# A change to a kernel

A Trainium2 kernel in raw Bass. Each change is traced through the code before it is run; then its result is given, and at the end why.

## The inputs

From the reference program:

~~~python
kernel_name = 'mk_adaln_d1_jaxref_r8_f9248b'
_drawn_inputs = setup_inputs
def setup_inputs(seed: int=0):
    np.random.seed(seed)
    _w = jnp.asarray
    def _L0_attn_setup():
        import jax, jax.numpy as jnp
        import numpy as np
        D_MODEL, D_QKV, N_HEADS = (128, 64, 16)
        key = jax.random.key(seed)
        k_x, k_qkv, k_out = jax.random.split(key, 3)
        X = jax.random.normal(k_x, (2, 256, D_MODEL), dtype=jnp.float32)
        W_qkv = jax.random.normal(k_qkv, (D_MODEL, 3 * D_QKV * N_HEADS), dtype=jnp.float32) * D_MODEL ** (-0.5)
        W_out = jax.random.normal(k_out, (D_QKV * N_HEADS, D_MODEL), dtype=jnp.float32) * (D_QKV * N_HEADS) ** (-0.5)
        return {'X': X, 'W_qkv': W_qkv, 'W_out': W_out}
    _L0_attn_in = _L0_attn_setup()
    def _L0_ffn_setup():
        import jax, jax.numpy as jnp
        import numpy as np
        E = 8
        TOP_K = 2
        DIM = 128
        HID = 256
        key = jax.random.key(seed)
        k1, k2, k3, k4, k5 = jax.random.split(key, 5)
        s = 0.02
        x = jax.random.normal(k1, (2, 256, DIM), dtype=jnp.float32)
        Wg = jax.random.normal(k2, (DIM, E), dtype=jnp.float32) * s
        W1 = jax.random.normal(k3, (E, DIM, HID), dtype=jnp.float32) * s
        W2 = jax.random.normal(k4, (E, DIM, HID), dtype=jnp.float32) * s
        W3 = jax.random.normal(k5, (E, HID, DIM), dtype=jnp.float32) * s
        return {'x': x, 'Wg': Wg, 'W1': W1, 'W2': W2, 'W3': W3}
    _L0_ffn_in = _L0_ffn_setup()
    _L0_c = _w((lambda *s: np.random.randn(*s).astype(np.float32) * 0.05)(1, 128))
    _L0_wmod = _w((lambda *s: np.random.randn(*s).astype(np.float32) * 0.05)(128, 6 * 128) * 128 ** (-0.5))
    _d = {'L0_attn_X': _L0_attn_in['X'], 'L0_attn_W_qkv': _L0_attn_in['W_qkv'], 'L0_attn_W_out': _L0_attn_in['W_out'], 'L0_ffn_Wg': _L0_ffn_in['Wg'], 'L0_ffn_W1': _L0_ffn_in['W1'], 'L0_ffn_W2': _L0_ffn_in['W2'], 'L0_ffn_W3': _L0_ffn_in['W3'], 'L0_c': _L0_c, 'L0_wmod': _L0_wmod}
    _x0 = _d['L0_attn_X']
    _d['L0_attn_X'] = jax.random.normal(jax.random.fold_in(jax.random.key(seed), 1), (1, 2048, 128), dtype=_x0.dtype)
    del _x0
    return _d
def setup_inputs(seed=0):
    import zlib
    import numpy as np
    out = dict(_drawn_inputs(seed))
    spreads = {}
    factors = {'L0_ffn_Wg': 8.0, 'L0_ffn_W1': 8.0, 'L0_ffn_W2': 8.0, 'L0_ffn_W3': 8.0}
    for name, (base, spread) in spreads.items():
        noise = np.random.default_rng([zlib.crc32(name.encode()), seed]).standard_normal(out[name].shape)
        drawn = base * np.exp(spread * noise) if base else spread * noise
        out[name] = jnp.asarray(drawn.astype(out[name].dtype))
    for name, factor in factors.items():
        out[name] = (out[name] * factor).astype(out[name].dtype)
    return out
~~~

## The kernel

This version passes the check below. Parts that the changes do not touch are left out, as marked.

~~~python
from contextlib import ExitStack
import concourse.bass as bass
from concourse import mybir
F32 = mybir.dt.float32
F32R = mybir.dt.float32r
ALU = mybir.AluOpType
ACT = mybir.ActivationFunctionType
AX_X = mybir.AxisListType.X
P = 128
BANK = 512
HEADS = 16
DH = 64
EPS = 1e-5
NEVER = -3.0e38
# ... lines 15 to 17 left out
POOL_PER_HALF = max(POOL_ADDS.values())
PT_RING = 4
RING = 3
NCHUNK = 4
KT = 16
STEPS = 2 * KT
# ... lines 24 to 29 stand in the diff
assert sum(MAX_BLOCKS) == MAX_FILLS and len(MAX_BLOCKS) == STEPS
def aux_work(t, prepare, prior, prior_odd):
    kt = t % KT
    work = []
    if prepare and t in PROJ_AT:
        work.append(("project", PROJ_AT.index(t)))
    if kt == DEN_AT and prior:
        work.append(("sums", 0))
    if kt == OUT_AT and prior and prior_odd:
        work += [("output", 0), ("output", 1)]
    if prepare:
        done = sum(MAX_BLOCKS[:t])
        work += [("maximum", m) for m in range(done, done + MAX_BLOCKS[t])]
    if prepare and t == TURN_AT:
        work.append(("turn", 0))
    return work
def layer(nc, X, W_qkv, W_out, Wg, W1, W2, W3, C, Wmod, out):
    tokens, D = X.shape[1], X.shape[2]
    E, _, HID = W1.shape
    TT = tokens // P
    HH = HID // P
    PAIRS = HEADS // 2
    assert D == P and tokens == NCHUNK * BANK and HEADS * DH == W_out.shape[0] and HH == 2 and TT == KT
    FILLS_MOD, FILLS_LN = 1, TT // 4
    FILLS_PREP = NCHUNK + MAX_FILLS + 1
    def head_work(i, par, t):
# ... lines 56 to 62 stand in the diff
    def turn_fills(i):
# ... lines 64 to 70 stand in the diff
            return ctx.enter_context(nc.sbuf_tensor(name, shape, dt))
        def sem(name):
            return ctx.enter_context(nc.semaphore(name))
        x = sb("x", [P, TT, D])
        hT = sb("hT", [P, tokens])
# ... lines 76 to 85 left out
        attn = sb("attn", [P, NCHUNK, BANK])
# ... lines 87 to 89 left out
        wo_pair = sb("wo_pair", [P, 2, D])
        wmod = sb("wmod", [P, 6 * D])
        den = wmod[:, 0:BANK]
        ident = sb("ident", [P, P])
        ones = sb("ones", [P, P])
        silu_c = sb("silu_c", [P, 4])
        c_wide = sb("c_wide", [P, P])
        mods = sb("mods", [P, 8])
        modt = sb("modt", [P, 8])
        gb_row = sb("gb_row", [P, D])
        gb_tmp = sb("gb_tmp", [P, 2 * D])
        rank = sb("rank", [P, TT, E])
        stats = sb("stats", [P, TT, 6])
        mv = sb("mv", [P, TT, 2])
        rstd, var, std = sb("rstd", [P, TT]), sb("var", [P, TT]), sb("std", [P, TT])
        xn = sb("xn", [P, 4, D])
# ... lines 106 to 108 left out
        score = ctx.enter_context(nc.psum_tensor("score", [P, RING, BANK], F32))
        out_acc = ctx.enter_context(nc.psum_tensor("out_acc", [P, 2, BANK], F32))
        aux = ctx.enter_context(nc.psum_tensor("aux", [P, RING, BANK], F32))
        flat = v_all[:, :, :].rearrange("p h n -> p (h n)")
        w1_sb = flat[:, 0:2048].rearrange("p (e n) -> p e n", e=E)
        w2_sb = flat[:, 2048:4096].rearrange("p (e n) -> p e n", e=E)
        w3_sb = flat[:, 4096:6144].rearrange("p (e n) -> p e n", e=E * HH)
        w3_raw = flat[:, 6144:8192].rearrange("p (e n) -> p e n", e=E * HH)
        up = flat[:, 8192:10240].rearrange("p (b h n) -> p b h n", b=2, h=HH)
        silu_g = flat[:, 10240:11264].rearrange("p (b n) -> p b n", b=2)
        moe = flat[:, 11264:11776].rearrange("p (t n) -> p t n", t=4)
        wg_sb = flat[:, 11776:11784]
        lg = flat[:, 11800:11928].rearrange("p (t e) -> p t e", e=E)
        lg2 = flat[:, 11928:12056].rearrange("p (t e) -> p t e", e=E)
        key = flat[:, 12056:12184].rearrange("p (t e) -> p t e", e=E)
        hot1 = flat[:, 12184:12312].rearrange("p (t e) -> p t e", e=E)
        hot2 = flat[:, 12312:12440].rearrange("p (t e) -> p t e", e=E)
# ... lines 126 to 131 stand in the diff
        consts = sem("consts")
        exp_c = sem("exp_c")
        silu_c_ok = sem("silu_c_ok")
        var_ok = sem("var_ok")
        std_ok = sem("std_ok")
        tile_ok = sem("tile_ok")
        fill = sem("fill")
        freed = sem("freed")
# ... lines 140 to 150 left out
        normed = sem("normed")
        logits_ok = sem("logits_ok")
        exp_ok = sem("exp_ok")
        weights_ok = sem("weights_ok")
        chunk_ok = sem("chunk_ok")
# ... lines 156 to 160 left out
        stored = sem("stored")
# ... lines 162 to 164 left out
        def pair_loop(eng, body):
            body(0)
            with eng.Fori(1, PAIRS - 1) as i:
                body(i)
# ... lines 169 to 176 stand in the diff
            return isinstance(i, int) and i == PAIRS - 1
        @block.sync
        def _(sp):
            sp.dma_start(silu_c[:, 0:1], C.rearrange("a d -> d a")).then_inc(modulation_in, 16)
# ... lines 181 to 183 left out
            for n in range(2):
                sp.dma_start(w_head[n][:, :], W_qkv[:, 3 * DH * n:3 * DH * n + 2 * DH]).then_inc(w_head_in[n], 16)
# ... lines 186 to 188 left out
            sp.wait_ge(v_ok, 2 * TT)
            sp.dma_start(v_h[0][:, :, :].rearrange("p k d -> p (k d)"), v_all[:, 0, :]).then_inc(v_in, 16)
            sp.wait_ge(freed, PROLOGUE)
            max_row(0)
            def body(i):
                k, moved = 0, turn_fills(i)
                for par in range(2):
                    nxt = 1 - par
                    if not is_last(i):
                        sp.wait_ge(freed, k + moved)
# ... lines 199 to 240 left out
            def body(i):
                for half in range(4):
                    done = POOL_PER_HALF * (4 * i + half)
                    for kt in sorted(POOL_ADDS)[1:]:
                        pool.wait_ge(expd, 128 * i + 32 * half + 2 * kt + 2)
                        if not (is_first(i) and half == 0 and kt == 1):
                            pool.wait_ge(pool_sum, done + POOL_ADDS[kt] - 1)
                        if kt > 1:
                            pool.tensor_tensor(sum_pool[:, :], sum_pool[:, :], probs[:, kt % PT_RING, :], ALU.add
                                               ).then_inc(pool_sum, 1)
                            continue
                        if not (is_first(i) and half == 0):
                            pool.wait_ge(sums_ok, 4 * i + half)
                        pool.tensor_tensor(sum_pool[:, :], probs[:, 0, :], probs[:, 1, :], ALU.add
                                           ).then_inc(pool_sum, 1)
            pair_loop(pool, body)
        @block.scalar
        def _(act):
# ... lines 259 to 262 left out
            def high_parts(n, c, k, moved):
# ... lines 264 to 268 left out
                act.copy(khl[n][0:DH, cols], aux[DH:P, k % RING, :]).then_inc(high_ok, 1)
            for c in range(NCHUNK):
                high_parts(0, c, FILLS_MOD + FILLS_LN + c, 0)
            for n in range(2 * TT):
                t, g = divmod(n, 2)
                act.wait_ge(v_fill, n + 1)
                act.copy(v_all[:, 8 * g:8 * g + 8, DH * t:DH * (t + 1)],
                         score[:, n % RING, :].rearrange("p (h d) -> p h d", d=DH)).then_inc(v_ok, 1)
            def slot_free(i, half, kt):
                if is_first(i) and half == 0 and kt < PT_RING:
                    return
                act.wait_ge(pv_ok, 64 * i + 16 * half + kt - PT_RING + 1)
# ... lines 281 to 285 left out
            def body(i):
                k, moved = 0, turn_fills(i)
                for par in range(2):
                    for t in range(STEPS):
                        for c in range(2):
                            act.wait_ge(scored, 128 * i + 64 * par + 2 * t + c + 1)
                            if c == 0:
                                slot_free(i, 2 * par + t // KT, t % KT)
                            act.activation(probs[:, t % PT_RING, BANK * c:BANK * (c + 1)],
                                           score[:, (par + 2 * t + c) % RING, :], ACT.Exp, scale=DH ** -0.5
                                           ).then_inc(expd, 1)
                        for what, n in head_work(i, par, t):
# ... lines 298 to 314 stand in the diff
            did = [0]
            def link(ins):
# ... lines 317 to 349 stand in the diff
                link(dve.tensor_scalar(size, size, TOP, None, ALU.max))
                link(dve.scalar_tensor_tensor(out=gate, in0=tmp, scalar=-1.0, in1=size, op0=ALU.add, op1=ALU.mult))
            for n in range(2):
                dve.memset(kh1[n][DH:DH + 1, :].bitcast(F32), 1.0)
            dve.wait_ge(exp_c, 1)
            link(dve.tensor_scalar_add(silu_c[:, 2:3], silu_c[:, 1:2], 1.0))
            link(dve.reciprocal(silu_c[:, 3:4], silu_c[:, 2:3]))
            link(dve.tensor_tensor(silu_c[:, 1:2], silu_c[:, 0:1], silu_c[:, 3:4], ALU.mult))
# ... lines 358 to 364 stand in the diff
            dve.wait_ge(freed, 1)
            dve.tensor_scalar_add(mods[:, 1:2], mods[:, 1:2], 1.0)
            dve.tensor_scalar_add(mods[:, 4:5], mods[:, 4:5], 1.0)
# ... lines 368 to 374 stand in the diff
                cols = slice(c * BANK, (c + 1) * BANK)
                dve.wait_ge(high_ok, chunks)
                dve.tensor_tensor(qlm[n][0:DH, cols], aux[0:DH, k % RING, :], qhh[n][0:DH, cols].bitcast(F32),
                                  ALU.subtract)
                dve.tensor_tensor(khl[n][DH:P, cols], aux[DH:P, k % RING, :], khl[n][0:DH, cols].bitcast(F32),
                                  ALU.subtract).then_inc(freed, 1)
            def block_max(m, k, moved):
                tile, c = divmod(m, NCHUNK)
                dve.wait_ge(fill, k + moved + 1)
                dve.tensor_reduce(max4[:, tile, c:c + 1], aux[:, k % RING, :], AX_X, ALU.max).then_inc(freed, 1)
                if m == MAX_FILLS - 1:
                    dve.wait_ge(freed, k + moved + 1)
                    dve.tensor_reduce(maxq[:, :], max4[:, :, :], AX_X, ALU.max).then_inc(max_ok, 1)
            def negative_rows(k, moved, heads):
                dve.wait_ge(fill, k + moved + 1)
                if heads is not None:
                    dve.wait_ge(row_in, 16 * heads)
                dve.tensor_scalar(neg_max[:, :], aux[0:KT, k % RING, 0:P], -1.0, None, ALU.mult).then_inc(freed, 1)
# ... lines 393 to 399 left out
            def add_step(i, half, kt):
                n = len(DVE_KTS) * (4 * i + half) + DVE_KTS.index(kt)
                dve.wait_ge(expd, 128 * i + 32 * half + 2 * kt + 2)
                if kt == DVE_KTS[0]:
                    if not (is_first(i) and half == 0):
                        dve.wait_ge(sums_ok, 4 * i + half)
                    dve.tensor_copy(sum_dve[:, :], probs[:, kt % PT_RING, :]).then_inc(dve_sum, 1)
                else:
                    dve.wait_ge(dve_sum, n)
                    dve.tensor_tensor(sum_dve[:, :], sum_dve[:, :], probs[:, kt % PT_RING, :], ALU.add
                                      ).then_inc(dve_sum, 1)
            def add_pool(halves):
# ... lines 412 to 420 stand in the diff
                    if part == 0:
                        dve.wait_ge(freed, taken)
                    cols = slice(part * P, (part + 1) * P)
                    dve.reciprocal(rden[:, cols], den[:, cols]).then_inc(inverted, 1)
                elif part == 4:
                    dve.wait_ge(inverted, 4 * halves)
                    dve.wait_ge(pv_ok, 16 * halves)
                    lower = 2 * f + 1 if odd else 2 * f
                    dve.tensor_tensor(attn[0:DH, lower, :], out_acc[0:DH, f, :], rden[0:DH, :], ALU.mult)
                else:
# ... lines 431 to 440 stand in the diff
                    for t in range(STEPS):
                        half, kt = 2 * par + t // KT, t % KT
                        prior = not (is_first(i) and half == 0)
                        if kt - 1 in DVE_KTS:
# ... lines 445 to 449 left out
                                add_step(i - 1, 3, KT - 1)
                        if kt == 1 and prior:
                            add_pool(4 * i + half)
                        for what, n in head_work(i, par, t):
# ... lines 454 to 526 stand in the diff
                        dve.wait_ge(moe_ok, E * j + e)
                    for t in range(4):
                        ins = dve.scalar_tensor_tensor(out=moe[:, t, :], in0=out_acc[:, e % 2, P * t:P * (t + 1)],
                                                       scalar=comb_j[:, t, e:e + 1], in1=moe[:, t, :],
                                                       op0=ALU.mult, op1=ALU.add)
                    ins.then_inc(moe_ok, 1)
                for b in range(E * HH):
                    e, h = divmod(b, HH)
                    dve.wait_ge(silu_ok, E * HH * j + b + 1)
                    if e >= 2:
# ... lines 537 to 542 stand in the diff
            chunk_loop(dve, combine)
        @block.tensor
        def _(pe):
            pe.wait_ge(modulation_in, 32)
            pe.wait_ge(silu_c_ok, 1)
            for n in range(6):
                pe.matmul(aux[:, 0, n:n + 1], wmod[:, n * D:(n + 1) * D], silu_c[:, 1:2], start=True, stop=True)
            pe.matmul(aux[:, 0, P:2 * P], c_wide[:, :], wmod[:, 5 * D:6 * D], start=True, stop=True).then_inc(fill, 1)
            def bank_free(k, moved=0):
                if k >= RING:
                    pe.wait_ge(freed, k + moved - RING + 1)
                elif k == 0:
                    pe.wait_ge(freed, moved)
            def turn_tiles(k, ready, tile):
                for q in range(TT // 4):
                    bank_free(k)
                    for t in range(4):
                        pe.wait_ge(tile_ok, ready(4 * q + t))
                        mm = pe.transpose(aux[:, k % RING, P * t:P * (t + 1)], tile(4 * q + t), ident[:, :])
                    mm.then_inc(fill, 1)
                    k += 1
            pe.wait_ge(consts, 3 + E)
# ... lines 565 to 568 left out
            pe.wait_ge(freed, k)
# ... lines 570 to 588 left out
            def turn_maxima(k, moved, heads):
                bank_free(k, moved)
                pe.wait_ge(max_ok, heads)
                pe.transpose(aux[0:KT, k % RING, 0:P], maxq[:, :], ident[:, :]).then_inc(fill, 1)
# ... lines 593 to 602 left out
            def scores(i, par, t, c):
# ... lines 604 to 606 left out
                if is_first(i) and n < 2:
                    pe.wait_ge(v_ok, 2 * TT - 1 + n)
                if t == 0 and c == 0:
                    pe.wait_ge(row_in, 16 * (2 * i + par + 1))
                if n >= RING:
                    pe.wait_ge(expd, 128 * i + n - RING + 1)
                elif n < 2 and not is_first(i):
                    pe.wait_ge(expd, 128 * i + n - 1)
                cols = slice(BANK * (2 * f + c), BANK * (2 * f + c + 1))
                o = score[:, n % RING, :]
                pe.matmul(o, khl[par][:, keys], qhh[par][:, cols], start=True, stop=False)
                pe.matmul(o, kh1[par][:, keys], qlm[par][:, cols], start=False, stop=True).then_inc(scored, 1)
            def values(i, par, t):
                f, kt = divmod(t, KT)
# ... lines 621 to 623 left out
                if kt == 0 and not (is_first(i) and par == 0):
                    pe.wait_ge(normed, 4 * i + 2 * par + f - 1)
                for c in range(2):
                    mm = pe.matmul(out_acc[DH * c:DH * (c + 1), f, :], v_h[par][:, kt, :],
# ... lines 628 to 647 stand in the diff
                    if n == 0:
# ... lines 649 to 661 stand in the diff
                    for t in range(STEPS):
                        work = head_work(i, par, t)
                        scores(i, par, t, 0)
                        for what, n in work[0:1]:
                            auxiliary(i, par, t, what, n, k, moved)
                        scores(i, par, t, 1)
                        for what, n in work[1:2]:
                            auxiliary(i, par, t, what, n, k + 1, moved)
                        if t > 0:
                            values(i, par, t - 1)
                        elif par == 1:
                            values(i, 0, STEPS - 1)
                        elif not is_first(i):
                            values(i - 1, 1, STEPS - 1)
                        for m, (what, n) in enumerate(work[2:]):
                            auxiliary(i, par, t, what, n, k + 2 + m, moved)
# ... lines 678 to 704 stand in the diff
                        for h in range(HH):
                            mm = pe.matmul(out_acc[:, e % 2, P * t:P * (t + 1)], up[:, e % 2, h, P * t:P * (t + 1)],
                                           w3_sb[:, HH * e + h, :], start=(h == 0), stop=(h == HH - 1))
                    mm.then_inc(down_ok, 1)
                for b in range(E * HH):
                    e, h = divmod(b, HH)
                    if not (is_first(j) and b < 2):
                        pe.wait_ge(up_ok, E * HH * j + b - 1)
                    for o, w in ((score, w1_sb), (aux, w2_sb)):
# ... lines 714 to 719 stand in the diff
            chunk_loop(pe, experts)
INPUTS = ["L0_attn_X", "L0_attn_W_qkv", "L0_attn_W_out", "L0_ffn_Wg", "L0_ffn_W1", "L0_ffn_W2", "L0_ffn_W3",
          "L0_c", "L0_wmod"]
# ... lines 723 to 739 left out
~~~

## The check

Each version is built for the chip and then run in the instruction-level simulator with its race detector on. The run must end, and the outputs must be finite and agree with the reference within bounds. A version can fail by a data race, a semaphore race, a deadlock, NaN or inf, wrong values, a read of memory that it has not written, or a refusal by the build. The simulator fills memory that was never written with NaN and refuses most reads of bytes that still belong to an earlier tile.

## Change 1, to the kernel above

~~~diff
--- before.py
+++ after.py
@@ -24,6 +24,8 @@
 DEN_AT = 3
 OUT_AT = 11
 PROJ_AT = (0, 2, 5, 7)
+LAST_OUT_AT = 8
+BACK_AT, NORM_AT, TURNED_AT, LOGITS_AT = 25, 28, 29, 30
 TURN_AT = 30
 MAX_FILLS = 4 * KT
 MAX_BLOCKS = (0,) * 9 + (3, 4, 2, 3, 4, 4, 4) + (2, 2, 4, 3, 3, 3, 3, 3, 3, 3, 3, 3, 3, 2, 0, 0)
@@ -56,7 +58,11 @@
         begins = isinstance(i, int) and i == 0
         ends = isinstance(i, int) and i == PAIRS - 1
         half = 2 * par + t // KT
-        return aux_work(t, not (ends and par == 1), not (begins and half == 0), half in (0, 3))
+        work = aux_work(t, not (ends and par == 1), not (begins and half == 0), half in (0, 3) and not (ends and half == 3))
+        if ends and par == 1:
+            work += {KT + LAST_OUT_AT: [("output", 0), ("output", 1)], BACK_AT: [("back", 0), ("back", 1)],
+                     TURNED_AT: [("turned", 0), ("turned", 1)], LOGITS_AT: [("logits", 0)]}.get(t, [])
+        return work
     FILLS_FIRST = sum(len(head_work(0, par, t)) for par in range(2) for t in range(STEPS))
     FILLS_TURN = sum(len(head_work(1, par, t)) for par in range(2) for t in range(STEPS))
     PROLOGUE = FILLS_MOD + FILLS_LN + FILLS_PREP
@@ -64,7 +70,8 @@
         if isinstance(i, int) and i == 0:
             return PROLOGUE
         return PROLOGUE + FILLS_FIRST - FILLS_TURN + FILLS_TURN * i
-    LAST = PAIRS * FILLS_TURN + PROLOGUE + FILLS_FIRST - FILLS_TURN - FILLS_PREP
+    LAST = turn_fills(PAIRS - 1) + sum(len(head_work(PAIRS - 1, par, t)) for par in range(2) for t in range(STEPS))
+    HALF_TILES = TT // 2
     ctx = ExitStack()
     with ctx:
         def sb(name, shape, dt=F32):
@@ -126,6 +133,11 @@
         comb = flat[:, 12440:12568].rearrange("p (t e) -> p t e", e=E)
         comb_j = flat[:, 12696:12728].rearrange("p (t e) -> p t e", e=E)
         top1, top2, pick, dlt, wt1, wt2 = (flat[:, 12728 + TT * n:12728 + TT * (n + 1)] for n in range(6))
+        xn2 = flat[:, 12840:12840 + HALF_TILES * D].rearrange("p (t n) -> p t n", n=D)
+        def ring_fill(k, moved):
+            return aux[:, k % RING, :], k + moved - RING + 1 if k >= RING else moved, k + moved + 1
+        def late_fill(k):
+            return (aux, score)[k % 2][:, 2, :], LAST + max(k - 1, 0), LAST + k + 1
         modulation_in, x_in, w_qkv_in = sem("modulation_in"), sem("x_in"), sem("w_qkv_in")
         w_head_in = [sem("w_head_in0"), sem("w_head_in1")]
         v_in, wo_in, row_in, ffn_in = sem("v_in"), sem("wo_in"), sem("row_in"), sem("ffn_in")
@@ -169,8 +181,11 @@
             body(PAIRS - 1)
         def chunk_loop(eng, body):
             body(0)
-            with eng.Fori(1, NCHUNK) as j:
+            body(1)
+            with eng.Fori(2, NCHUNK) as j:
                 body(j)
+        def is_number(j, block_number, n):
+            return isinstance(j, int) and block_number == n
         def is_first(i):
             return isinstance(i, int) and i == 0
         def is_last(i):
@@ -298,17 +313,28 @@
                             if what == "project":
                                 high_parts(1 - par, n, k, moved)
                             k += 1
+                        if is_last(i) and par == 1 and t == NORM_AT - 1:
+                            root(0)
+            def root(f):
+                tiles = slice(HALF_TILES * f, HALF_TILES * (f + 1))
+                act.wait_ge(var_ok, 2 + f)
+                act.sqrt(std[:, tiles], var[:, tiles]).then_inc(std_ok, 1)
+            def exp_logits(f):
+                tiles = slice(HALF_TILES * f, HALF_TILES * (f + 1))
+                act.wait_ge(logits_ok, 1 + f)
+                act.activation(wt2[:, tiles], dlt[:, tiles], ACT.Exp).then_inc(exp_ok, 1)
             pair_loop(act, body)
-            act.wait_ge(var_ok, 2)
-            act.sqrt(std[:, :], var[:, :]).then_inc(std_ok, 1)
-            act.wait_ge(logits_ok, 1)
-            act.activation(wt2[:, :], dlt[:, :], ACT.Exp).then_inc(exp_ok, 1)
+            exp_logits(0)
             def gates(j):
                 for b in range(E * HH):
                     act.wait_ge(hg_ok, E * HH * j + b + 1)
                     if not (is_first(j) and b < 2):
                         act.wait_ge(up_ok, E * HH * j + b - 1)
                     act.activation(silu_g[:, b % 2, :], score[:, b % 2, :], ACT.Silu).then_inc(silu_ok, 1)
+                    if is_number(j, E * HH * j + b, 15):
+                        root(1)
+                    if is_number(j, E * HH * j + b, 24):
+                        exp_logits(1)
             chunk_loop(act, gates)
         @block.vector
         def _(dve):
@@ -317,33 +343,30 @@
                 did[0] += 1
                 ins.then_inc(dve_did, 1)
                 dve.wait_ge(dve_did, did[0])
-            def normalise(t):
-                dve.tensor_scalar(xn[:, t % 4, :], x[:, t, :], mv[:, t, 0:1], rstd[:, t:t + 1],
+            def normalise(t, to):
+                dve.tensor_scalar(to, x[:, t, :], mv[:, t, 0:1], rstd[:, t:t + 1],
                                   ALU.subtract, ALU.mult).then_inc(tile_ok, 1)
-            def statistics(n):
-                for t in range(TT - 1):
+            def variances(t0, t1):
+                for t in range(t0, t1 - 1):
                     dve.bn_stats(stats[:, t, :], x[:, t, :])
-                link(dve.bn_stats(stats[:, TT - 1, :], x[:, TT - 1, :]))
-                for t in range(TT - 1):
+                link(dve.bn_stats(stats[:, t1 - 1, :], x[:, t1 - 1, :]))
+                for t in range(t0, t1 - 1):
                     dve.bn_aggr(mv[:, t, :], stats[:, t, :])
-                link(dve.bn_aggr(mv[:, TT - 1, :], stats[:, TT - 1, :]))
-                dve.tensor_scalar_add(var[:, :], mv[:, :, 1], EPS).then_inc(var_ok, 1)
+                link(dve.bn_aggr(mv[:, t1 - 1, :], stats[:, t1 - 1, :]))
+                dve.tensor_scalar_add(var[:, t0:t1], mv[:, t0:t1, 1], EPS).then_inc(var_ok, 1)
+            def inverse_roots(t0, t1, n):
+                r, s, v = (a[:, t0:t1] for a in (rstd, std, var))
                 dve.wait_ge(std_ok, n)
-                link(dve.reciprocal(rstd[:, :], std[:, :]))
-                link(dve.tensor_tensor(std[:, :], rstd[:, :], rstd[:, :], ALU.mult))
-                link(dve.tensor_tensor(std[:, :], std[:, :], var[:, :], ALU.mult))
-                link(dve.tensor_scalar(std[:, :], std[:, :], -0.5, 1.5, ALU.mult, ALU.add))
-                link(dve.tensor_tensor(rstd[:, :], rstd[:, :], std[:, :], ALU.mult))
-                for t in range(4):
-                    normalise(t)
-            def modulated(k, shift, scale):
-                for q in range(TT // 4):
-                    dve.wait_ge(fill, k + q + 1)
-                    dve.tensor_scalar(hT[:, q * BANK:(q + 1) * BANK], aux[:, (k + q) % RING, :],
-                                      mods[:, scale:scale + 1], mods[:, shift:shift + 1],
-                                      ALU.mult, ALU.add).then_inc(freed, 1)
-                    for t in range(4 * (q + 1), min(4 * (q + 2), TT)):
-                        normalise(t)
+                link(dve.reciprocal(r, s))
+                link(dve.tensor_tensor(s, r, r, ALU.mult))
+                link(dve.tensor_tensor(s, s, v, ALU.mult))
+                link(dve.tensor_scalar(s, s, -0.5, 1.5, ALU.mult, ALU.add))
+                link(dve.tensor_tensor(r, r, s, ALU.mult))
+            def modulate(c, place, shift, scale):
+                bank, _, filled = place
+                dve.wait_ge(fill, filled)
+                dve.tensor_scalar(hT[:, c * BANK:(c + 1) * BANK], bank, mods[:, scale:scale + 1],
+                                  mods[:, shift:shift + 1], ALU.mult, ALU.add).then_inc(freed, 1)
             def floor_gate(gate, tmp, size):
                 link(dve.scalar_tensor_tensor(out=size, in0=gate, scalar=-1.0, in1=gate, op0=ALU.mult, op1=ALU.max))
                 link(dve.tensor_scalar(tmp, gate, 0.0, 2.0, ALU.is_ge, ALU.mult))
@@ -358,7 +381,10 @@
             dve.wait_ge(consts, 1)
             dve.tensor_scalar(c_wide[:, :], ones[:, :], silu_c[:, 1:2], None, ALU.mult).then_inc(silu_c_ok, 1)
             dve.wait_ge(x_in, 16)
-            statistics(1)
+            variances(0, TT)
+            inverse_roots(0, TT, 1)
+            for t in range(4):
+                normalise(t, xn[:, t, :])
             dve.wait_ge(fill, 1)
             dve.tensor_copy(mods[:, 0:5], aux[:, 0, 0:5])
             dve.tensor_copy(gb_row[:, :], aux[:, 0, P:2 * P]).then_inc(freed, 1)
@@ -368,7 +394,10 @@
             floor_gate(mods[:, 2:3], modt[:, 0:1], modt[:, 1:2])
             floor_gate(gb_row[:, :], gb_tmp[:, 0:D], gb_tmp[:, D:2 * D])
             k = FILLS_MOD
-            modulated(k, 0, 1)
+            for q in range(NCHUNK):
+                modulate(q, ring_fill(k + q, 0), 0, 1)
+                for t in range(4 * (q + 1), min(4 * (q + 2), TT)):
+                    normalise(t, xn[:, t % 4, :])
             k += FILLS_LN
             dve.memset(y[:, :], 0.0)
             def split(n, c, k, chunks):
@@ -412,9 +441,10 @@
                 dve.wait_ge(pool_sum, POOL_PER_HALF * halves)
                 dve.wait_ge(dve_sum, len(DVE_KTS) * halves)
                 dve.tensor_tensor(sum_dve[:, :], sum_dve[:, :], sum_pool[:, :], ALU.add).then_inc(sums_ok, 1)
-            def take_sums(k, moved):
-                dve.wait_ge(fill, k + moved + 1)
-                dve.tensor_copy(den, aux[:, k % RING, :]).then_inc(freed, 1)
+            def take_sums(place):
+                bank, _, filled = place
+                dve.wait_ge(fill, filled)
+                dve.tensor_copy(den, bank).then_inc(freed, 1)
             def divide(halves, half, part, taken):
                 odd, f = divmod(half, 2)
                 if part < 4:
@@ -431,10 +461,68 @@
                     upper = 2 * f if odd else 2 * f + 1
                     dve.tensor_tensor(attn[DH:P, upper, :], out_acc[DH:P, f, :], rden[DH:P, :], ALU.mult
                                       ).then_inc(normed, 1)
-            def add_output(c, k, moved):
+            def add_output(c, place):
+                bank, _, filled = place
                 cols = slice(c * BANK, (c + 1) * BANK)
-                dve.wait_ge(fill, k + moved + 1)
-                dve.tensor_tensor(y[:, cols], y[:, cols], aux[:, k % RING, :], ALU.add).then_inc(freed, 1)
+                dve.wait_ge(fill, filled)
+                dve.tensor_tensor(y[:, cols], y[:, cols], bank, ALU.add).then_inc(freed, 1)
+            def gate_output(f, done):
+                dve.wait_ge(freed, done)
+                for c in (2 * f, 2 * f + 1):
+                    cols = slice(c * BANK, (c + 1) * BANK)
+                    dve.tensor_scalar(y[:, cols], y[:, cols], mods[:, 2:3], None, ALU.mult).then_inc(tile_ok, 1)
+            def residual(c, place):
+                bank, _, filled = place
+                dve.wait_ge(fill, filled)
+                rows = x[:, 4 * c:4 * c + 4, :].rearrange("p t c -> p (t c)")
+                dve.tensor_tensor(rows, rows, bank, ALU.add).then_inc(freed, 1)
+            def second_variances(f, done):
+                dve.wait_ge(freed, done)
+                variances(HALF_TILES * f, HALF_TILES * (f + 1))
+            def second_norm(f, n0, n1):
+                if n0 == 0:
+                    inverse_roots(HALF_TILES * f, HALF_TILES * (f + 1), 2 + f)
+                for n in range(n0, n1):
+                    normalise(HALF_TILES * f + n, xn2[:, n, :])
+            def scale_w3():
+                dve.wait_ge(ffn_in, 64)
+                dve.tensor_tensor(w3_sb, w3_raw, gb_row[:, :].rearrange("p (o n) -> p o n", o=1)
+                                  .to_broadcast([P, E * HH, D]), ALU.mult).then_inc(weights_ok, 1)
+            def wide(column):
+                return column.rearrange("p (t o) -> p t o", o=1).to_broadcast([P, HALF_TILES, E])
+            def choose(f, logits, top, hot):
+                tiles = slice(HALF_TILES * f, HALF_TILES * (f + 1))
+                link(dve.tensor_reduce(top[:, tiles], logits[:, tiles, :], AX_X, ALU.max))
+                link(dve.tensor_tensor(key[:, tiles, :], logits[:, tiles, :], wide(top[:, tiles]), ALU.is_equal))
+                link(dve.tensor_tensor(key[:, tiles, :], key[:, tiles, :], rank[:, tiles, :], ALU.mult))
+                link(dve.tensor_reduce(pick[:, tiles], key[:, tiles, :], AX_X, ALU.max))
+                link(dve.tensor_tensor(hot[:, tiles, :], rank[:, tiles, :], wide(pick[:, tiles]), ALU.is_equal))
+            def choose_first(f, place):
+                bank, _, filled = place
+                tiles = slice(HALF_TILES * f, HALF_TILES * (f + 1))
+                dve.wait_ge(fill, filled)
+                dve.tensor_copy(lg[:, tiles, :].rearrange("p t e -> p (t e)"), bank[:, 0:HALF_TILES * E]
+                                ).then_inc(freed, 1)
+                dve.wait_ge(freed, filled)
+                dve.wait_ge(consts, 3 + E)
+                choose(f, lg, top1, hot1)
+            def choose_second(f):
+                tiles = slice(HALF_TILES * f, HALF_TILES * (f + 1))
+                link(dve.scalar_tensor_tensor(out=lg2[:, tiles, :], in0=hot1[:, tiles, :], scalar=NEVER,
+                                              in1=lg[:, tiles, :], op0=ALU.mult, op1=ALU.add))
+                choose(f, lg2, top2, hot2)
+                dve.tensor_tensor(dlt[:, tiles], top2[:, tiles], top1[:, tiles], ALU.subtract).then_inc(logits_ok, 1)
+            def expert_weights(f):
+                tiles = slice(HALF_TILES * f, HALF_TILES * (f + 1))
+                w1, w2, d = wt1[:, tiles], wt2[:, tiles], dlt[:, tiles]
+                h1, h2 = hot1[:, tiles, :], hot2[:, tiles, :]
+                dve.wait_ge(exp_ok, 1 + f)
+                link(dve.tensor_scalar_add(d, w2, 1.0))
+                link(dve.reciprocal(w1, d))
+                link(dve.tensor_tensor(w2, w2, w1, ALU.mult))
+                link(dve.tensor_tensor(h1, h1, wide(w1), ALU.mult))
+                link(dve.tensor_tensor(h2, h2, wide(w2), ALU.mult))
+                dve.tensor_tensor(comb[:, tiles, :], h1, h2, ALU.add).then_inc(weights_ok, 1)
             def body(i):
                 k, moved = 0, turn_fills(i)
                 for par in range(2):
@@ -454,73 +542,81 @@
                             if what == "project":
                                 split(1 - par, n, k, 4 * (2 * i + par + 1) + n + 1)
                             elif what == "sums":
-                                take_sums(k, moved)
+                                take_sums(ring_fill(k, moved))
                                 taken = k + moved + 1
                             elif what == "output":
-                                add_output(2 * ((half - 1) % 2) + n, k, moved)
+                                add_output(2 * ((half - 1) % 2) + n, ring_fill(k, moved))
                             elif what == "maximum":
                                 block_max(n, k, moved)
+                            elif what == "turn":
+                                negative_rows(k, moved, 2 * i + par + 1)
+                            elif what == "back":
+                                residual(n, ring_fill(k, moved))
+                            elif what == "turned":
+                                modulate(n, ring_fill(k, moved), 3, 4)
                             else:
-                                negative_rows(k, moved, 2 * i + par + 1)
+                                choose_first(0, ring_fill(k, moved))
+                                choose_second(0)
                             k += 1
-                        if prior and 1 <= kt - DEN_AT <= 6:
+                        if prior and not (is_last(i) and half == 3) and 1 <= kt - DEN_AT <= 6:
                             divide(4 * i + half, (half - 1) % 4, kt - DEN_AT - 1, taken)
+                        if not (is_last(i) and half == 3):
+                            continue
+                        if 1 <= kt - DEN_AT <= 3:
+                            for part in range(2):
+                                divide(4 * i + half, half - 1, 2 * (kt - DEN_AT - 1) + part, taken)
+                        if kt == LAST_OUT_AT - 1:
+                            scale_w3()
+                        if kt == LAST_OUT_AT:
+                            gate_output(0, k + moved)
+                        if t == BACK_AT:
+                            second_variances(0, k + moved)
+                        if t == NORM_AT:
+                            second_norm(0, 0, HALF_TILES)
             pair_loop(dve, body)
-            add_step(PAIRS - 1, 3, KT - 1)
-            add_pool(4 * PAIRS)
-            k = LAST
-            take_sums(k, 0)
-            for part in range(6):
-                divide(4 * PAIRS, 3, part, k + 1)
-            for n in range(2):
-                add_output(2 + n, k + 1 + n, 0)
-            k += 3
-            dve.wait_ge(freed, k)
-            for q in range(NCHUNK):
-                cols = slice(q * BANK, (q + 1) * BANK)
-                dve.tensor_scalar(y[:, cols], y[:, cols], mods[:, 2:3], None, ALU.mult).then_inc(tile_ok, 1)
-            for q in range(NCHUNK):
-                dve.wait_ge(fill, k + 1)
-                rows = x[:, 4 * q:4 * q + 4, :].rearrange("p t c -> p (t c)")
-                dve.tensor_tensor(rows, rows, aux[:, k % RING, :], ALU.add).then_inc(freed, 1)
-                k += 1
-            dve.wait_ge(freed, k)
-            statistics(2)
-            modulated(k, 3, 4)
-            k += FILLS_LN
-            dve.wait_ge(ffn_in, 64)
-            for n in range(E * HH):
-                dve.tensor_tensor(w3_sb[:, n, :], w3_raw[:, n, :], gb_row[:, :], ALU.mult)
-            dve.wait_ge(fill, k + 1)
-            dve.tensor_copy(lg[:, :, :].rearrange("p t e -> p (t e)"), aux[:, k % RING, 0:TT * E]).then_inc(freed, 1)
-            dve.wait_ge(freed, k + 1)
-            dve.wait_ge(consts, 3 + E)
-            def wide(column):
-                return column.rearrange("p (t o) -> p t o", o=1).to_broadcast([P, TT, E])
-            def choose(logits, top, hot):
-                link(dve.tensor_reduce(top, logits, AX_X, ALU.max))
-                link(dve.tensor_tensor(key, logits, wide(top), ALU.is_equal))
-                link(dve.tensor_tensor(key, key, rank[:, :, :], ALU.mult))
-                link(dve.tensor_reduce(pick, key, AX_X, ALU.max))
-                link(dve.tensor_tensor(hot, rank[:, :, :], wide(pick), ALU.is_equal))
-            choose(lg, top1, hot1)
-            link(dve.scalar_tensor_tensor(out=lg2, in0=hot1, scalar=NEVER, in1=lg, op0=ALU.mult, op1=ALU.add))
-            choose(lg2, top2, hot2)
-            dve.tensor_tensor(dlt, top2, top1, ALU.subtract).then_inc(logits_ok, 1)
-            dve.wait_ge(exp_ok, 1)
-            link(dve.tensor_scalar_add(dlt, wt2, 1.0))
-            link(dve.reciprocal(wt1, dlt))
-            link(dve.tensor_tensor(wt2, wt2, wt1, ALU.mult))
-            link(dve.tensor_tensor(hot1, hot1, wide(wt1), ALU.mult))
-            link(dve.tensor_tensor(hot2, hot2, wide(wt2), ALU.mult))
-            dve.tensor_tensor(comb, hot1, hot2, ALU.add).then_inc(weights_ok, 1)
-            dve.wait_ge(weights_ok, 1)
+            expert_weights(0)
+            def late(n):
+                if n == 0:
+                    add_step(PAIRS - 1, 3, KT - 1)
+                elif n == 1:
+                    add_pool(4 * PAIRS)
+                elif n == 3:
+                    take_sums(late_fill(0))
+                    for part in (0, 1):
+                        divide(4 * PAIRS, 3, part, LAST + 1)
+                elif n in (4, 5):
+                    for part in (2 * n - 6, 2 * n - 5):
+                        divide(4 * PAIRS, 3, part, LAST + 1)
+                elif n == 9:
+                    for c in range(2):
+                        add_output(2 + c, late_fill(1 + c))
+                elif n == 10:
+                    gate_output(1, LAST + 3)
+                elif n == 12:
+                    for c in range(2):
+                        residual(2 + c, late_fill(3 + c))
+                elif n == 14:
+                    second_variances(1, LAST + 5)
+                elif n == 16:
+                    second_norm(1, 0, 4)
+                elif n == 17:
+                    second_norm(1, 4, HALF_TILES)
+                elif n in (19, 20):
+                    modulate(2 + n - 19, late_fill(5 + n - 19), 3, 4)
+                elif n == 22:
+                    choose_first(1, late_fill(7))
+                elif n == 23:
+                    choose_second(1)
+                elif n == 25:
+                    expert_weights(1)
             def combine(j):
-                if not is_first(j):
-                    dve.wait_ge(stored, 16 * j)
-                dve.tensor_copy(moe, x[:, bass.ds(4 * j, 4), :]).then_inc(chunk_ok, 1)
-                dve.tensor_copy(comb_j, comb[:, bass.ds(4 * j, 4), :]).then_inc(chunk_ok, 1)
-                dve.wait_ge(chunk_ok, 2 * j + 2)
+                def begin():
+                    if not is_first(j):
+                        dve.wait_ge(stored, 16 * j)
+                    dve.wait_ge(weights_ok, 2 if isinstance(j, int) else 3)
+                    dve.tensor_copy(moe, x[:, bass.ds(4 * j, 4), :]).then_inc(chunk_ok, 1)
+                    dve.tensor_copy(comb_j, comb[:, bass.ds(4 * j, 4), :]).then_inc(chunk_ok, 1)
+                    dve.wait_ge(chunk_ok, 2 * j + 2)
                 def add_expert(e):
                     dve.wait_ge(down_ok, E * j + e + 1)
                     if not (is_first(j) and e == 0):
@@ -537,6 +633,10 @@
                         dve.wait_ge(down_ok, E * j + e - 1)
                     dve.tensor_tensor(up[:, e % 2, h, :], silu_g[:, b % 2, :], aux[:, b % 2, :],
                                       ALU.mult).then_inc(up_ok, 1)
+                    if b == 2:
+                        begin()
+                    if isinstance(j, int):
+                        late(E * HH * j + b)
                     if h == HH - 1 and e >= 1:
                         add_expert(e - 1)
                 add_expert(E - 1)
@@ -628,20 +728,48 @@
                                    probs[:, t % PT_RING, BANK * (c ^ par):BANK * ((c ^ par) + 1)],
                                    start=(kt == 0), stop=(kt == KT - 1))
                 mm.then_inc(pv_ok, 1)
-            def sum_keys(halves, odd, k, moved):
-                bank_free(k, moved)
+            def sum_keys(halves, odd, place):
+                bank, free, _ = place
+                pe.wait_ge(freed, free)
                 pe.wait_ge(sums_ok, halves)
                 for c in range(2):
-                    mm = pe.matmul(aux[DH * c:DH * (c + 1), k % RING, :], ones[:, 0:DH],
+                    mm = pe.matmul(bank[DH * c:DH * (c + 1), :], ones[:, 0:DH],
                                    sum_dve[:, BANK * (c ^ odd):BANK * ((c ^ odd) + 1)], start=True, stop=True)
                 mm.then_inc(fill, 1)
-            def project_out(f, n, k, moved, halves, pairs):
-                bank_free(k, moved)
+            def project_out(f, n, place, halves, pairs):
+                bank, free, _ = place
+                pe.wait_ge(freed, free)
                 if n == 0:
                     pe.wait_ge(normed, halves)
                     pe.wait_ge(wo_in, 64 * pairs)
-                pe.matmul(aux[:, k % RING, :], wo_pair[:, n, :], attn[:, 2 * f + n, :], start=True, stop=True
-                          ).then_inc(fill, 1)
+                pe.matmul(bank, wo_pair[:, n, :], attn[:, 2 * f + n, :], start=True, stop=True).then_inc(fill, 1)
+            READY = [TT + (2 + HALF_TILES) * f for f in range(2)]
+            def back(f, n, place):
+                bank, free, _ = place
+                pe.wait_ge(freed, free)
+                pe.wait_ge(tile_ok, READY[f] + n + 1)
+                c = 2 * f + n
+                for t in range(4):
+                    mm = pe.transpose(bank[:, P * t:P * (t + 1)], y[:, c * BANK + P * t:c * BANK + P * (t + 1)],
+                                      ident[:, :])
+                mm.then_inc(fill, 1)
+            def turned(f, n, place):
+                bank, free, _ = place
+                pe.wait_ge(freed, free)
+                for t in range(4):
+                    pe.wait_ge(tile_ok, READY[f] + 2 + 4 * n + t + 1)
+                    mm = pe.transpose(bank[:, P * t:P * (t + 1)], xn2[:, 4 * n + t, :], ident[:, :])
+                mm.then_inc(fill, 1)
+            def gate_logits(f, place):
+                bank, _, filled = place
+                if f == 0:
+                    pe.wait_ge(ffn_in, 64)
+                pe.wait_ge(freed, filled - 1)
+                for t in range(HALF_TILES):
+                    tile = HALF_TILES * f + t
+                    mm = pe.matmul(bank[:, E * t:E * (t + 1)], hT[:, P * tile:P * (tile + 1)], wg_sb,
+                                   start=True, stop=True)
+                mm.then_inc(fill, 1)
             def auxiliary(i, par, t, what, n, k, moved):
                 half = 2 * par + t // KT
                 if what == "project":
@@ -649,13 +777,19 @@
                         pe.wait_ge(w_head_in[1 - par], 16 * (i + par + 1))
                     project(1 - par, n, k, moved)
                 elif what == "sums":
-                    sum_keys(4 * i + half, ((half - 1) % 4) // 2, k, moved)
+                    sum_keys(4 * i + half, ((half - 1) % 4) // 2, ring_fill(k, moved))
                 elif what == "output":
-                    project_out((half - 1) % 2, n, k, moved, 4 * i + half, i + par)
+                    project_out((half - 1) % 2, n, ring_fill(k, moved), 4 * i + half, i + par)
                 elif what == "maximum":
                     query_scores(1 - par, n, k, moved)
+                elif what == "turn":
+                    turn_maxima(k, moved, 2 * i + par + 2)
+                elif what == "back":
+                    back(0, n, ring_fill(k, moved))
+                elif what == "turned":
+                    turned(0, n, ring_fill(k, moved))
                 else:
-                    turn_maxima(k, moved, 2 * i + par + 2)
+                    gate_logits(0, ring_fill(k, moved))
             def body(i):
                 k, moved = 0, turn_fills(i)
                 for par in range(2):
@@ -678,27 +812,27 @@
                         k += len(work)
             pair_loop(pe, body)
             values(PAIRS - 1, 1, STEPS - 1)
-            k = LAST
-            sum_keys(4 * PAIRS, 1, k, 0)
-            for n in range(2):
-                project_out(1, n, k + 1 + n, 0, 4 * PAIRS, PAIRS)
-            k += 3
-            turn_tiles(k, lambda t: TT + t // 4 + 1, lambda t: y[:, P * t:P * (t + 1)])
-            k += NCHUNK
-            turn_tiles(k, lambda t: TT + NCHUNK + t + 1, lambda t: xn[:, t % 4, :])
-            k += FILLS_LN
-            pe.wait_ge(ffn_in, 64)
-            pe.wait_ge(freed, k)
-            for t in range(TT):
-                mm = pe.matmul(aux[:, k % RING, E * t:E * (t + 1)], hT[:, P * t:P * (t + 1)], wg_sb,
-                               start=True, stop=True)
-            mm.then_inc(fill, 1)
-            pe.wait_ge(freed, k + 1)
+            pe.wait_ge(freed, LAST)
+            def late(n):
+                if n == 3:
+                    sum_keys(4 * PAIRS, 1, late_fill(0))
+                elif n == 8:
+                    for c in range(2):
+                        project_out(1, c, late_fill(1 + c), 4 * PAIRS, PAIRS)
+                elif n == 11:
+                    for c in range(2):
+                        back(1, c, late_fill(3 + c))
+                elif n in (18, 19):
+                    turned(1, n - 18, late_fill(5 + n - 18))
+                elif n == 21:
+                    gate_logits(1, late_fill(7))
             def experts(j):
                 def down(e):
                     pe.wait_ge(up_ok, E * HH * j + HH * (e + 1))
                     if e == 0:
                         pe.wait_ge(weights_ok, 1)
+                    if is_first(j) and e == 1:
+                        pe.wait_ge(normed, 4 * PAIRS)
                     if not (is_first(j) and e < 2):
                         pe.wait_ge(moe_ok, E * j + e - 1)
                     for t in range(4):
@@ -714,6 +848,8 @@
                         mm = pe.matmul(o[:, b % 2, :], w[:, e, P * h:P * (h + 1)],
                                        hT[:, bass.ds(BANK * j, BANK)], start=True, stop=True)
                     mm.then_inc(hg_ok, 1)
+                    if isinstance(j, int):
+                        late(E * HH * j + b)
                     if h == HH - 1 and e >= 1:
                         down(e - 1)
                 down(E - 1)
~~~

### Trace

1. The diff, hunk by hunk.
- Constants: `LAST_OUT_AT`, `BACK_AT`, `NORM_AT`, `TURNED_AT`, `LOGITS_AT`.
- `head_work`: the last head's second half moves "output" to t=24 and gains "back" (25), "turned" (29), "logits" (30). `LAST` is recomputed.
- `xn2` in `v_all`; `ring_fill`, `late_fill` (banks aux[2], score[2]).
- `chunk_loop`: bodies 0 and 1 unrolled, then 2..3 in a loop.
- ACT: `root(0)` at t=27, `exp_logits(0)` after the pair loop, `root(1)` at n=15, `exp_logits(1)` at n=24.
- DVE: statistics, normalisation, modulation, top-2 and weights split into halves; `late(n)`; `begin()` at b=2.
- PE: place-based helpers, `late(n)`, a new `normed` wait in `down(1)`.

2. Fill numbering. For the last head, `aux_work` has `prepare` False, so t=3 and t=19 carry "sums", then 24 two outputs, 25 two backs, 29 two turned, 30 one logits: 9 fills. `LAST` sums exactly these onto `turn_fills(PAIRS - 1)`, and the engines that count k do so through `head_work`. Head par=0 of the last pair keeps its old list, so counts there do not move. `ring_fill` for k<3 waits `freed >= moved`, stronger than the old `bank_free`, and otherwise k+moved-2 as before.

3. Does `late_fill` collide with the expert banks? Experts use `score[:, b % 2]` and `aux[:, b % 2]`, banks 0 and 1; late fills use bank 2 of each. Fill k reuses the bank of k-2 and waits `freed >= LAST+k-1`, which means fills 0..k-2 are drained. k=0 and 1 wait LAST. Score bank 2 was last written by n=1+2·30+1=62; late fill 1 comes at n=8, after `sum_keys` waited `sums_ok >= 32`, a count that rests on all probs. Closed. The Trainium skill's PSUM page counts collisions by bank and quadrant, and different banks run clean.

4. out_acc. `down(0)` at b=3 writes bank 0, whose last reader is the division of half 2 at kt=6 of half 3 (`normed` 31). PE passed `pe.wait_ge(normed, halves)` with halves=28+3=31 in `project_out` at t=24. `down(1)` at b=5 writes bank 1, which holds half 3 until DVE `late(5)`. The new `pe.wait_ge(normed, 4 * PAIRS)` holds it for 32. Could that hang? DVE at b=5 needs silu 6, from hg 6, which PE issued before `down(1)`; and `down_ok >= 1`, from b=3. It reaches `late(5)`. Closed.

5. Last head in the loop, as a chain. DVE kt 4,5,6 divides parts 0-1, 2-3, 4-5. At t=24 PE fills two outputs; DVE adds, and `gate_output(0, k + moved)` waits both frees, so y chunks 0 and 1 have their final sums (half 3 maps to f=0). `tile_ok` goes 16 to 18. PE "back" at 25 needs `READY[0]`+n+1 = 17, 18. DVE residual, then `second_variances` waits the frees and makes `var_ok` 2. ACT waits it after t=27; scores up to 27 lie behind PE's "back" in PE order, but "back" needs only DVE at t=24. `std_ok` 2 releases DVE at t=28. `second_norm` takes `tile_ok` 18 to 26; "turned" at 29 waits 19..26. Modulation then frees both, and `gate_logits(0)` waits `filled - 1`, exactly those. No cycle: each wait points to an earlier step of the chain.

6. Would modulation overwrite an hT still in use by projections? Projection for the last head occurs in par=0 at t=0,2,5,7; par=1 has none. DVE has consumed those fills in order. hT columns 0..1023 are free.

7. `xn2` spans 12840..13864. Each head takes 1024 columns, so this is heads 12 and 13; the last pair uses 14 and 15 (14336 up). The six 16-wide columns end at 12824, below 12840. The move of heads 12 and 13 into `v_h` precedes the value matmuls whose `pv_ok` DVE has waited. `lg`, `key`, `hot1` lie in heads 11 and 12, equally past. `w3_sb` is in heads 4 and 5. No overlap with live data.

8. `scale_w3` at t=23 waits `ffn_in` 64 inside the loop, formerly after it. If the queue that issues these loads waited on something after t=23, DVE would stall for ever. The lines issuing them are left out; nothing printed shows such a wait, so no finding rests on it. The operands are legal: `gb_row` seen as [P,1,D] broadcast to 16 rows, all SBUF.

9. `late` by numbers, n = 16j+b over j=0,1. DVE n=1 makes `sums_ok` 32; PE n=3 makes the sums fill; DVE n=3 copies `den`, parts 0-1; n=4 parts 2-3; n=5 parts 4-5. PE n=8 projects (fill 2 waits LAST+1, given at n=3). DVE n=9 adds, giving LAST+3; n=10 gates, `tile_ok` 26 to 28. PE n=11 waits `READY[1]`=26, so 27 and 28, and frees LAST+2, LAST+3. DVE n=12 residual gives LAST+5; n=14 `var_ok` 3. ACT after silu 15 makes `std_ok` 3; DVE n=16,17 take `tile_ok` to 36; PE n=18,19 wait 29..36. DVE 19,20 modulate: LAST+7. PE n=21 waits filled-1 = LAST+7. DVE 22, 23 give `logits_ok` 2; ACT after silu 24 gives `exp_ok` 2; DVE 25 weights. Each producer stands at a number not above its consumer's, and on equal numbers (n=3, n=19) the PE late step comes after its hg matmul, so silu and DVE's product can run.

10. Is PE able to starve DVE at n=21? PE waits there for DVE `late(20)`; that needs fill LAST+7 from PE n=19, already issued. DVE's b=20 product needs hg 21, issued. Closed.

11. `weights_ok` takes three increments, all by DVE: w3, first half, second half. PE's wait for 1 means w3 exactly. `begin` waits 2 for j=0,1 (tiles 0..7) and 3 for the loop (tiles 8..15, written at n=25 in j=1). x tiles 8..15 were finished at n=12. `moe` is written at b=2, before `add_expert(0)` at b=3, and after `stored` of the previous chunk.

12. Second-half reuse of `xn2` at n=16: PE's "turned(0)" reads ended before the fills that DVE modulated. hT columns 1024.. are written at n=19,20 while PE in j=1 reads 512..1023; disjoint. For j=2, PE has already waited LAST+7 at n=21.

13. DVE reading its own results: the VectorE page warns that a read straight after a write on the same engine needs a semaphore. `inverse_roots` and `choose` use `link`; `choose_first` waits `freed` after the copy; `second_variances` waits after residual; `expert_weights` waits `exp_ok`. In `variances`, `link` on the last of eight waits for its completion, and earlier ones precede it in a strict FIFO. `link` counts stay Python integers, since the linked helpers run only in unrolled bodies (last pair, j of 0 and 1).

14. Weighing: no fault is found in the printed lines. The riskiest new access is `down(1)` onto out_acc bank 1, closed by the wait on `normed` 32. The remaining doubt is the unseen issue point of the `ffn_in` loads against the earlier wait at t=23. The forecast is a pass.

Verdict before the run: it passes the check (chance of passing: 80 in 100).

### Result

The version passed the check.

## Why change 1 passed

A near version deadlocked:

~~~text
DeadlockException: Deadlock detected!
simulate(): machine quiescent with 40 timeline(s) still parked — deadlock:
  Core 0: DVE waits for PE, PE waits for DVE.
  The program has branches, so an instruction said to be still to come may never run.
  Core 0: DVE is stuck at I-4732 (EventSemaphore, just before kernel.py:625): down_ok (Sem136) is 1 and must be >= 2. PE I-8618 (Matmult, kernel.py:840) would add 1, but
~~~

From that version to this one:

~~~diff
--- before.py
+++ after.py
@@ -636,8 +636,8 @@
                     if b == 2:
                         begin()
+                    if isinstance(j, int):
+                        late(E * HH * j + b)
                     if h == HH - 1 and e >= 1:
                         add_expert(e - 1)
-                    if isinstance(j, int):
-                        late(E * HH * j + b)
                 add_expert(E - 1)
             chunk_loop(dve, combine)
~~~

The riskiest place is the hand-over of `out_acc` bank 1 in chunk 0. PE's `down(1)`, issued at b=5, now holds behind `pe.wait_ge(normed, 4 * PAIRS)`, that is 32. DVE raises `normed` to 32 only in `late(5)`, by `divide(4 * PAIRS, 3, part, LAST + 1)` with part 5. At the same b=5 DVE also runs `add_expert(1)`, whose first line waits `down_ok` for 2, which `down(1)` must raise. So DVE must run `late(5)` before `add_expert(1)`.

This version does: `late(E * HH * j + b)` stands above `add_expert(e - 1)`. At b=5 DVE first needs only `silu_ok` 6 and `down_ok` 1, both from work PE issued earlier. `late(5)` itself waits `inverted` for 128, which DVE raises, and `pv_ok` for 512, from value matmuls PE issued before the chunks. `normed` then reaches 32 and `down(1)` runs.

The near version differs only in having `late` below `add_expert`. DVE then stops in `add_expert(1)`, and PE stops in `down(1)`, before its matmuls, for `normed`. The message gives DVE's side: `down_ok (Sem136) is 1 and must be >= 2`, with DVE and PE waiting on each other. Its text breaks off before PE's wait, so `normed` as PE's wait is read from the code.

The deciding rule comes from the code: an engine runs its own stream in order, so a wait must not stand ahead of the instruction that lets its producer go.

On a chip. No chip run of this version is shown, and a pass in the simulator leaves that open.

The trace in hindsight. Step 4 decided it: it asked whether the new `normed` wait could hang and walked DVE at b=5 to `late(5)`, though it did not quote the order of `late` and `add_expert`.

Step 2, "`LAST` sums exactly these": the sum runs over both heads, 73 + 9 = 82 fills.

Step 9, "on equal numbers (n=3, n=19)": PE's n=19 fill is read by DVE at n=20. The equal pairs are n=3 and n=5, the latter being `late(5)` and `down(1)`.

Step 13, "run only in unrolled bodies": `inverse_roots(0, TT, 1)` runs in the prologue and `expert_weights(0)` after `pair_loop`. Its "last of eight" holds for the two halves; `variances(0, TT)` in the prologue runs over sixteen tiles.

Step 8 left its point open, since the lines that issue the loads are left out. The pass settles in the simulator that the wait for `ffn_in` does not stall DVE for ever.

To carry over. When late work is threaded into a loop shared by two engines, and one engine gains a wait that this work satisfies, check at that trip that the other engine does the work before its own wait on the first engine's result.
